# A change to a kernel

A Trainium2 kernel in Tile for eight cores. Each change is traced through the code before it is run; then its result is given, and at the end why.

## The inputs

From the reference program:

~~~python
kernel_name = 'mk_macaron_d1_jaxref_r4_137a34'
_drawn_inputs = setup_float32
def setup_float32(seed: int=0):
    np.random.seed(seed)
    _w = jnp.asarray
    def _L0_attn_setup():
        import jax, jax.numpy as jnp
        import numpy as np
        B, N, C = (4, 1370, 256)
        H, DH = (16, C // 16)
        N_ROPE = 1369
        def _rotate_half(x):
            x1, x2 = jnp.split(x, 2, axis=-1)
            return jnp.concatenate([-x2, x1], axis=-1)
        def _rope_apply(x, sin, cos):
            return x * cos + _rotate_half(x) * sin
        key = jax.random.key(0)
        ks = jax.random.split(key, 7)
        return {'x': jax.random.normal(ks[0], (B, N, C), dtype=jnp.float32), 'sin': jax.random.normal(ks[1], (N_ROPE, DH), dtype=jnp.float32), 'cos': jax.random.normal(ks[2], (N_ROPE, DH), dtype=jnp.float32), 'w_qkv': jax.random.normal(ks[3], (C, 3 * C), dtype=jnp.float32) * C ** (-0.5), 'b_qkv': jax.random.normal(ks[4], (3 * C,), dtype=jnp.float32) * 0.02, 'w_proj': jax.random.normal(ks[5], (C, C), dtype=jnp.float32) * C ** (-0.5), 'b_proj': jax.random.normal(ks[6], (C,), dtype=jnp.float32) * 0.02}
    _L0_attn_in = _L0_attn_setup()
    def _L0_ffn_setup():
        import jax, jax.numpy as jnp
        import numpy as np
        B, T, D, F_FF, E, TOP_K = (8, 512, 256, 1024, 8, 2)
        CAP_FACTOR = 1.25
        key = jax.random.key(0)
        ks = jax.random.split(key, 7)
        s = 0.02
        return {'x': jax.random.normal(ks[0], (B, T, D), dtype=jnp.float32), 'w_router': jax.random.normal(ks[1], (D, E), dtype=jnp.float32) * s, 'b_router': jnp.zeros((E,), dtype=jnp.float32), 'w1': jax.random.normal(ks[2], (E, D, F_FF), dtype=jnp.float32) * s, 'b1': jnp.zeros((E, F_FF), dtype=jnp.float32), 'w2': jax.random.normal(ks[3], (E, F_FF, D), dtype=jnp.float32) * s, 'b2': jnp.zeros((E, D), dtype=jnp.float32)}
    _L0_ffn_in = _L0_ffn_setup()
    _d = {'L0_attn_x': _L0_attn_in['x'], 'L0_attn_sin': _L0_attn_in['sin'], 'L0_attn_cos': _L0_attn_in['cos'], 'L0_attn_w_qkv': _L0_attn_in['w_qkv'], 'L0_attn_b_qkv': _L0_attn_in['b_qkv'], 'L0_attn_w_proj': _L0_attn_in['w_proj'], 'L0_attn_b_proj': _L0_attn_in['b_proj'], 'L0_ffn_w_router': _L0_ffn_in['w_router'], 'L0_ffn_b_router': _L0_ffn_in['b_router'], 'L0_ffn_w1': _L0_ffn_in['w1'], 'L0_ffn_b1': _L0_ffn_in['b1'], 'L0_ffn_w2': _L0_ffn_in['w2'], 'L0_ffn_b2': _L0_ffn_in['b2']}
    _x0 = _d['L0_attn_x']
    _d['L0_attn_x'] = jax.random.normal(jax.random.fold_in(jax.random.key(0), 1), (2, 2048, 256), dtype=_x0.dtype)
    del _x0
    return _d
def setup_float32(seed=0):
    import zlib
    import numpy as np
    out = dict(_drawn_inputs(seed))
    spreads = {'L0_ffn_b_router': (0.0, 0.1), 'L0_ffn_b1': (0.0, 0.318), 'L0_ffn_b2': (0.0, 0.1)}
    factors = {}
    for name, (base, spread) in spreads.items():
        noise = np.random.default_rng([zlib.crc32(name.encode()), seed]).standard_normal(out[name].shape)
        drawn = base * np.exp(spread * noise) if base else spread * noise
        out[name] = jnp.asarray(drawn.astype(out[name].dtype))
    for name, factor in factors.items():
        out[name] = (out[name] * factor).astype(out[name].dtype)
    return out
def setup_inputs():
    return {k: jnp.asarray(v).astype(jnp.bfloat16) for k, v in setup_float32(0).items()}
~~~

## The kernel

This version passes the check below.

~~~python
import numpy as np
import ml_dtypes
import concourse.bass as bass
from concourse import mybir
from concourse.kernels.custom_comms.mesh import tile_mesh_allgather_device, tile_mesh_alltoall_device
BF = mybir.dt.bfloat16
F32 = mybir.dt.float32
U32 = mybir.dt.uint32
ALU = mybir.AluOpType
ACTF = mybir.ActivationFunctionType
AX = mybir.AxisListType
GROUPS = [list(range(8))]
CAP = 640
def input_shard_spec():
    return {}
NS = 112
ENG_PE = mybir.EngineType.PE
def _consts():
    p = np.arange(128)
    ident = np.eye(128)
    ustrict = (p[:, None] < p[None, :]).astype(np.float32)
    ones = np.ones((128, 128))
    perm = ((p[:, None] == p[None, :] + 16) & (p[None, :] % 32 < 16)).astype(np.float32)
    return np.concatenate([ident, ustrict, ones, perm], axis=1).astype(ml_dtypes.bfloat16)
def kernel(tc, ins, outs):
    nc = tc.nc
    x, out = ins["L0_attn_x"][:], outs[0][:]
    V, A, P, T, SP = nc.vector, nc.scalar, nc.gpsimd, nc.tensor, nc.sync
    pid = nc.sync.partition_id()
    cb_d = nc.inline_tensor(_consts(), name="cbf")
    sm_d = nc.inline_tensor(np.tile(np.arange(8.0), (128, 4)).astype(np.float32), name="cio8")
    iota_d = nc.inline_tensor(np.repeat(np.arange(1.0, NS + 1), 8)[None, :].astype(ml_dtypes.bfloat16), name="ciota")
    pre_d = nc.inline_tensor(np.concatenate([np.ones((679, 16)), np.zeros((679, 16))], axis=1).astype(ml_dtypes.bfloat16), name="cpre")
    mk_d = nc.inline_tensor((np.arange(8)[None, :] < np.arange(8)[:, None]).astype(ml_dtypes.bfloat16), name="mkc")
    with (
        tc.sbuf_pool(name="w", bufs=1) as wp,
        tc.sbuf_pool(name="sb", bufs=1) as sb,
        tc.sbuf_pool(name="rot", bufs=2) as rp,
        tc.sbuf_pool(name="pp", bufs=4) as ppool,
        tc.psum_pool(name="big", bufs=3) as big,
        tc.psum_pool(name="acc", bufs=2) as accp,
        tc.tile_pool(name="dram", bufs=1, space=bass.MemoryType.DRAM) as dp,
        tc.manual_schedule(engines={ENG_PE, mybir.EngineType.SP}),
    ):
        def ps_big(dtype=F32):
            return big.tile([128, 1024], dtype, name="psb", tag="big")
        def ps_acc():
            return accp.tile([128, 512], F32, name="psa", tag="acc")
        xb = sb.tile([128, 4, 256], BF, name="xb")
        xv = x.rearrange("b n d -> (b n) d").rearrange("(i p c) d -> c p i d", c=8, p=128)
        SP.dma_start(out=xb[:], in_=xv[bass.ds(pid, 1)].squeeze(0))
        wrb = wp.tile([128, 2, 8], BF, name="wrb")
        A.dma_start(out=wrb[:], in_=ins["L0_ffn_w_router"][:].rearrange("(k p) e -> p k e", p=128))
        cb = wp.tile([128, 512], BF, name="cb")
        A.dma_start(out=cb[:], in_=cb_d[:, :])
        ident, ustrict, ones, perm = (cb[:, k * 128:(k + 1) * 128] for k in range(4))
        brt = wp.tile([128, 8], BF, name="brt")
        A.dma_start(out=brt[:], in_=ins["L0_ffn_b_router"][:].partition_broadcast(128))
        io8 = wp.tile([128, 32], F32, name="io8")
        A.dma_start(out=io8[:], in_=sm_d[:, :])
        iota8 = io8[:].rearrange("p (i e) -> p i e", e=8)
        maskc = wp.tile([128, 8], BF, name="maskc")
        SP.dma_start(out=maskc[:], in_=mk_d[bass.ds(pid, 1), :].squeeze(0).partition_broadcast(128))
        iotaE = wp.tile([128, NS, 8], BF, name="iotaE")
        SP.dma_start(out=iotaE[:].rearrange("p s e -> p (s e)"), in_=iota_d[0, :].partition_broadcast(128))
        w1all = wp.tile([128, 8, 2, 1024], BF, name="w1all")
        w2all = wp.tile([128, 8, 8, 256], BF, name="w2all")
        w1t = [w1all[:, e] for e in range(8)]
        w2t = [w2all[:, e] for e in range(8)]
        def load_expert(e, gate=None):
            d = SP.dma_start(out=w1t[e], in_=ins["L0_ffn_w1"][e].rearrange("(k p) f -> p k f", p=128))
            if gate is not None:
                tc.add_manual_dep(d.ins, gate.ins.name, mybir.DependencyInfo(mybir.DependencyClass.Sync, mybir.DependencyReason.DATA), reason="weights behind the choice exchange")
            SP.dma_start(out=w2t[e], in_=ins["L0_ffn_w2"][e].rearrange("(c p) d -> p c d", p=128))
        b1r = wp.tile([64, 128], BF, name="b1r")
        b2t = wp.tile([128, 8, 256], BF, name="b2t")
        wqkv = wp.tile([128, 2, 768], BF, name="wqkv")
        bqkv = wp.tile([1, 768], BF, name="bqkv")
        bpt = wp.tile([1, 256], BF, name="bpt")
        wpj = wp.tile([128, 4, 256], BF, name="wpj")
        csd = dp.tile([2048, 32], BF, name="csd")
        csn = wp.tile([128, 2, 32], BF, name="csn")
        SP.dma_start(out=b1r[:], in_=ins["L0_ffn_b1"][:].rearrange("e (c f) -> (e c) f", c=8))
        load_expert(0)
        SP.dma_start(out=b2t[:].rearrange("p e d -> p (e d)"), in_=ins["L0_ffn_b2"][:].rearrange("e d -> (e d)").partition_broadcast(128))
        def qkv_loads():
            SP.dma_start(out=wqkv[:], in_=ins["L0_attn_w_qkv"][:].rearrange("(k p) f -> p k f", p=128))
            SP.dma_start(out=bqkv[:], in_=ins["L0_attn_b_qkv"][:].unsqueeze(0))
            SP.dma_start(out=csd[0:679, :], in_=pre_d[:, :])
            SP.dma_start(out=csd[679:2048, 0:16], in_=ins["L0_attn_cos"][:, :])
            SP.dma_start(out=csd[679:2048, 16:32], in_=ins["L0_attn_sin"][:, :])
        def late_loads(gate):
            for e in range(1, 8):
                load_expert(e, gate)
                gate = None
                if e == 3:
                    qkv_loads()
            csv = csd[:, :].rearrange("(u p c) s -> c p u s", p=128, c=8)
            SP.dma_start(out=csn[:], in_=csv[bass.ds(pid, 1)].squeeze(0))
            SP.dma_start(out=bpt[:], in_=ins["L0_attn_b_proj"][:].unsqueeze(0))
            wpv = ins["L0_attn_w_proj"][:].rearrange("(g h d) c -> h d g c", g=4, h=4)
            for h in range(4):
                SP.dma_start(out=wpj[32 * h:32 * h + 16, :, :], in_=wpv[h])
        mhalf = wp.tile([128, 4], F32, name="mhalf")
        P.memset(mhalf[:], -0.5)
        P.memset(wpj[:], 0.0)
        v1all = sb.tile([128, 2, 8, 4, 32], BF, name="v1all")
        P.memset(v1all[:], 1.0)
        SS = sb.tile([128, 8192], BF, name="SS")
        S, Sw = (SS[:, o_:o_ + 4096].rearrange("p (i s e) -> p i s e", i=4, e=8) for o_ in (0, 4096))
        P.memset(Sw[:, :, NS:128, :], 0.0)
        def warm(n, src):
            w = ps_big()
            for _ in range(n):
                T.matmul(w[:, 0:512], lhsT=src[:, 0:128], rhs=src[:, 0:512], start=True, stop=True)
        pcs0 = ps_acc()
        for k in range(2):
            T.matmul(pcs0[:, 0:8], lhsT=ones, rhs=wrb[:, k, :], start=(k == 0), stop=(k == 1))
        wc = wp.tile([128, 2, 8], F32, name="wc")
        V.scalar_tensor_tensor(out=wc[:], in0=pcs0[:, 0:8].unsqueeze(1).to_broadcast([128, 2, 8]), scalar=-1.0 / 256, in1=wrb[:], op0=ALU.mult, op1=ALU.add)
        wch = wp.tile([128, 2, 8], BF, name="wch")
        V.tensor_copy(out=wch[:], in_=wc[:])
        wcl = wp.tile([128, 2, 8], BF, name="wcl")
        V.tensor_tensor(out=wcl[:], in0=wc[:], in1=wch[:], op=ALU.subtract)
        def stats(src, i, mv):
            st = rp.tile([128, 6], F32, name="st", tag="st")
            V.bn_stats(out=st[:], in_=src[:, i, :])
            V.bn_aggr(out=mv[:, i, :], in_=st[:])
        def rstd(mv, rs, sl):
            n = len(range(*sl.indices(4)))
            P.tensor_scalar(out=rs[:, sl], in0=mv[:, sl, 1], scalar1=1e-5, scalar2=None, op0=ALU.add)
            P.tensor_tensor(out=rs[:, sl], in0=rs[:, sl], in1=mhalf[:, 0:n], op=ALU.pow)
        class St:
            pass
        def alloc_state(nm):
            s = St()
            for n_, sh, dt_ in (("mv", [128, 4, 2], F32), ("rs", [128, 4], F32), ("lg", [128, 4, 8], F32), ("mx", [128, 4, 8], F32), ("ix", [128, 4, 8], U32),
                                ("ixf", [128, 4, 2], F32), ("m0", [128, 4, 8], BF), ("m1", [128, 4, 8], BF), ("mm", [128, 4, 8], BF),
                                ("gt", [128, 4, 8], F32), ("gs", [128, 4], F32), ("xn", [128, 4, 256], BF), ("lo", [128, 4, 256], BF), ("hi", [128, 4, 256], BF)):
                setattr(s, n_, sb.tile(sh, dt_, name=n_ + nm, tag=n_))
            return s
        def front(s, src, tl, split):
            n = len(tl)
            sl = slice(tl[0], tl[-1] + 1, tl[1] - tl[0])
            if split:
                for i in tl:
                    A.copy(out=s.hi[:, i, :], in_=src[:, i, :])
                    P.tensor_tensor(out=s.lo[:, i, :], in0=src[:, i, :], in1=s.hi[:, i, :], op=ALU.subtract)
                parts = [(s.hi, (wch, wcl)), (s.lo, (wch,))]
            else:
                parts = [(src, (wch, wcl))]
            xts = []
            for pi, (sx, ws_) in enumerate(parts):
                pt = ps_big(BF)
                for j, i in enumerate(tl):
                    for k in range(2):
                        T.transpose(out=pt[:, (j * 2 + k) * 128:(j * 2 + k + 1) * 128], in_=sx[:, i, k * 128:(k + 1) * 128], identity=ident)
                xt = sb.tile([128, n * 256], BF, name="xt", tag=f"xt{n}{pi}")
                h_ = n * 128
                A.copy(out=xt[:, 0:h_], in_=pt[:, 0:h_])
                A.copy(out=xt[:, h_:2 * h_], in_=pt[:, h_:2 * h_])
                xts.append(xt)
            for i in tl:
                stats(src, i, s.mv)
            rstd(s.mv, s.rs, sl)
            pl = ps_acc()
            for j in range(n):
                seq = [(xt, w_, k) for xt, (_, ws_) in zip(xts, parts) for w_ in ws_ for k in range(2)]
                for q, (xt, w_, k) in enumerate(seq):
                    T.matmul(pl[:, j * 8:(j + 1) * 8], lhsT=xt[:, (j * 2 + k) * 128:(j * 2 + k + 1) * 128], rhs=w_[:, k, :], start=(q == 0), stop=(q == len(seq) - 1))
            lg, mx, ix = s.lg, s.mx, s.ix
            sh = [128, n, 8]
            V.tensor_tensor(out=lg[:, sl, :], in0=pl[:, 0:8 * n].rearrange("p (i e) -> p i e", e=8), in1=s.rs[:, sl].unsqueeze(2).to_broadcast(sh), op=ALU.mult)
            V.tensor_tensor(out=lg[:, sl, :], in0=lg[:, sl, :], in1=brt[:].unsqueeze(1).to_broadcast(sh), op=ALU.add)
            for i in tl:
                V.max(out=mx[:, i, :], in_=lg[:, i, :])
                V.max_index(out=ix[:, i, :], in_max=mx[:, i, :], in_values=lg[:, i, :])
            V.tensor_copy(out=s.ixf[:, sl, :], in_=ix[:, sl, 0:2])
            V.tensor_tensor(out=s.m0[:, sl, :], in0=iota8[:, 0:n, :], in1=s.ixf[:, sl, 0:1].to_broadcast(sh), op=ALU.is_equal)
            V.tensor_tensor(out=s.m1[:, sl, :], in0=iota8[:, 0:n, :], in1=s.ixf[:, sl, 1:2].to_broadcast(sh), op=ALU.is_equal)
            V.tensor_tensor(out=s.mm[:, sl, :], in0=s.m0[:, sl, :], in1=s.m1[:, sl, :], op=ALU.add)
            return xts[0]
        def side(s, src, tl):
            n = len(tl)
            sl = slice(tl[0], tl[-1] + 1, tl[1] - tl[0])
            sh = [128, n, 8]
            for i in tl:
                V.tensor_scalar(out=s.xn[:, i, :], in0=src[:, i, :], scalar1=s.mv[:, i, 0:1], scalar2=s.rs[:, i:i + 1], op0=ALU.subtract, op1=ALU.mult)
            V.tensor_tensor(out=s.gt[:, sl, :], in0=s.lg[:, sl, :], in1=s.mx[:, sl, 0:1].to_broadcast(sh), op=ALU.subtract)
            A.activation(out=s.gt[:, sl, :], in_=s.gt[:, sl, :], func=ACTF.Exp)
            V.tensor_reduce(out=s.gs[:, sl], in_=s.gt[:, sl, :], axis=AX.X, op=ALU.add)
            V.reciprocal(out=s.gs[:, sl], in_=s.gs[:, sl])
            V.tensor_tensor(out=s.gt[:, sl, :], in0=s.gt[:, sl, :], in1=s.gs[:, sl].unsqueeze(2).to_broadcast(sh), op=ALU.mult)
        def build_s(key):
            for i in range(4):
                V.tensor_tensor(out=S[:, i, 0:NS], in0=iotaE[:], in1=key[:, i:i + 1, :].to_broadcast([128, NS, 8]), op=ALU.is_equal)
        ovf = [None]
        def flag_value(kmx):
            pf = ps_big(BF)
            T.transpose(out=pf[0:1, 0:128], in_=kmx[:], identity=ident)
            fl = sb.tile([1, 2], F32, name="fl", tag="fl")
            V.tensor_reduce(out=fl[:, 0:1], in_=pf[0:1, 0:128], axis=AX.X, op=ALU.max)
            V.tensor_scalar(out=fl[:, 1:2], in0=fl[:, 0:1], scalar1=NS + 0.5, scalar2=None, op0=ALU.is_gt)
            fi = sb.tile([1, 1], mybir.dt.int32, name="fi", tag="fi")
            V.tensor_copy(out=fi[:], in_=fl[:, 1:2])
            ovf[0] = nc.values_load(fi[0:1, 0:1], min_val=0, max_val=1)
        def experts(xn, wb, dst, src, hooks={}):
            bufT = sb.tile([128, 2, 8, NS], BF, name="bufT", tag="bufT")
            hs = NS // 2
            pbs = [ps_big(), ps_big()]
            for i in range(4):
                for k in range(2):
                    for hf in range(2):
                        T.matmul(pbs[k][:, hf * 512:hf * 512 + hs * 8], lhsT=xn[:, i, k * 128:(k + 1) * 128], rhs=S[:, i, hf * hs:(hf + 1) * hs, :].rearrange("p s e -> p (s e)"), start=(i == 0), stop=(i == 3))
            for k in range(2):
                for hf in range(2):
                    o_, i_ = bufT[:, k, :, hf * hs:(hf + 1) * hs].rearrange("p e s -> p s e"), pbs[k][:, hf * 512:hf * 512 + hs * 8].rearrange("p (s e) -> p s e", e=8)
                    if k == 0:
                        V.tensor_copy(out=o_, in_=i_)
                    else:
                        A.copy(out=o_, in_=i_)
            for i in range(4):
                (V if i < 2 else P).tensor_tensor(out=Sw[:, i, 0:NS], in0=S[:, i, 0:NS], in1=wb[:, i:i + 1, :].to_broadcast([128, NS, 8]), op=ALU.mult)
            ST = sb.tile([128, 4, 8, 128], BF, name="ST", tag="ST")
            def st_build(i):
                pst = ps_big(BF)
                for e in range(8):
                    T.transpose(out=pst[:, e * 128:(e + 1) * 128], in_=Sw[:, i, :, e], identity=ident)
                if i % 2 == 0:
                    V.tensor_copy(out=ST[:NS, i], in_=pst[:NS].rearrange("p (e t) -> p e t", e=8))
                else:
                    A.copy(out=ST[:NS, i], in_=pst[:NS].rearrange("p (e t) -> p e t", e=8))
            hsb, gl = {}, {}
            def w1_stage(e):
                h = ps_big()
                hv = h[:].rearrange("p (c s) -> p c s", s=128)
                hsb[e] = rp.tile([128, 8, NS], F32, name="hsb", tag="hsb")
                gl[e] = rp.tile([128, 8, NS], BF, name="gl", tag="gl")
                for c in range(8):
                    for k in range(2):
                        T.matmul(hv[:, c, 0:NS], lhsT=w1t[e][:, k, c * 128:(c + 1) * 128], rhs=bufT[:, k, e, :], start=(k == 0), stop=(k == 1))
                for q in range(2):
                    V.tensor_tensor(out=hsb[e][:, 4 * q:4 * q + 4, :], in0=hv[:, 4 * q:4 * q + 4, 0:NS], in1=b1c[:, e * 8 + 4 * q:e * 8 + 4 * q + 4].unsqueeze(2).to_broadcast([128, 4, NS]), op=ALU.add)
                    last_gelu[0] = A.activation(out=gl[e][:, 4 * q:4 * q + 4, :], in_=hsb[e][:, 4 * q:4 * q + 4, :], func=ACTF.Gelu)
            w1_stage(0)
            w1_stage(1)
            st_build(0)
            st_build(1)
            st_build(2)
            st_build(3)
            y = [ps_acc(), ps_acc()]
            obs = {}
            def w2_stage(e):
                o = ps_big()
                for c in range(8):
                    T.matmul(o[:NS, 0:256], lhsT=gl[e][:, c, :], rhs=w2t[e][:, c, :], start=(c == 0), stop=(c == 7))
                obs[e] = rp.tile([128, 256], BF, name="ob", tag="ob")
                V.tensor_tensor(out=obs[e][:NS], in0=o[:NS, 0:256], in1=b2t[:NS, e, :], op=ALU.add)
            def comb(e):
                for i in (0, 2, 1, 3):
                    T.matmul(y[i % 2][:, (i // 2) * 256:(i // 2) * 256 + 256], lhsT=ST[:NS, i, e, :], rhs=obs[e][:NS], start=(e == 0 and i < 2), stop=(e == 7), skip_group_check=True)
            for e in range(8):
                if e >= 1 and e + 1 < 8:
                    w1_stage(e + 1)
                if e in hooks:
                    hooks[e]()
                w2_stage(e)
                if e:
                    comb(e - 1)
            comb(7)
            for hf in range(2):
                V.tensor_tensor(out=dst[:, hf::2, :], in0=src[:, hf::2, :], in1=y[hf][:].rearrange("p (i d) -> p i d", d=256), op=ALU.add)
        def one_expert(e, xn, keyf, wb, dst):
            ks = rp.tile([128, 4], BF, name="ks", tag="ks")
            V.tensor_copy(out=ks[:], in_=keyf[:, :, bass.ds(e, 1)].squeeze(2))
            kw_ = rp.tile([128, 4], BF, name="kw", tag="kw")
            V.tensor_copy(out=kw_[:], in_=wb[:, :, bass.ds(e, 1)].squeeze(2))
            w1s = SS[:, 1024:3072].rearrange("p (k f) -> p k f", k=2)
            V.tensor_copy(out=w1s, in_=w1all[:, bass.ds(e, 1)].squeeze(1))
            w2s = SS[:, 3072:5120].rearrange("p (c f) -> p c f", c=8)
            V.tensor_copy(out=w2s, in_=w2all[:, bass.ds(e, 1)].squeeze(1))
            b1s = sb.tile([128, 8], F32, name="b1s", tag="b1s")
            V.tensor_copy(out=b1s[:], in_=b1c[:].rearrange("p (e c) -> p e c", c=8)[:, bass.ds(e, 1)].squeeze(1))
            b2s = SS[:, 6912:7168]
            V.tensor_copy(out=b2s, in_=b2t[:, bass.ds(e, 1)].squeeze(1))
            Se = SS[:, 0:1024].rearrange("p (w i s) -> p w i s", w=2, i=4)
            V.memset(Se, 0.0)
            V.tensor_tensor(out=Se[:, 0, :, 0:NS], in0=iotaE[:, :, 0].unsqueeze(1).to_broadcast([128, 4, NS]), in1=ks[:].unsqueeze(2).to_broadcast([128, 4, NS]), op=ALU.is_equal)
            V.tensor_tensor(out=Se[:, 1, :, 0:NS], in0=Se[:, 0, :, 0:NS], in1=kw_[:].unsqueeze(2).to_broadcast([128, 4, NS]), op=ALU.mult)
            pb = ps_big()
            for k in range(2):
                for i in range(4):
                    T.matmul(pb[:, k * 512:k * 512 + 128], lhsT=xn[:, i, k * 128:(k + 1) * 128], rhs=Se[:, 0, i, :], start=(i == 0), stop=(i == 3))
            be = SS[:, 6656:6912].rearrange("p (k s) -> p k s", k=2)
            V.tensor_copy(out=be, in_=pb[:].rearrange("p (k s) -> p k s", k=2)[:, :, 0:128])
            pst = accp.tile([128, 1024], BF, name="psst", tag="acc")
            for i in range(4):
                T.transpose(out=pst[:, i * 128:(i + 1) * 128], in_=Se[:, 1, i, :], identity=ident)
            STe = SS[:, 6144:6656].rearrange("p (i t) -> p i t", i=4)
            V.tensor_copy(out=STe, in_=pst[:, 0:512].rearrange("p (i t) -> p i t", i=4))
            h = ps_big()
            hv = h[:].rearrange("p (c s) -> p c s", s=128)
            for c in range(8):
                for k in range(2):
                    T.matmul(hv[:, c, :], lhsT=w1s[:, k, c * 128:(c + 1) * 128], rhs=be[:, k, :], start=(k == 0), stop=(k == 1))
            ge = SS[:, 5120:6144].rearrange("p (c s) -> p c s", c=8)
            for c in range(8):
                A.activation(out=ge[:, c, :], in_=hv[:, c, :], func=ACTF.Gelu, bias=b1s[:, c:c + 1])
            o = ps_big()
            for c in range(8):
                T.matmul(o[:, 0:256], lhsT=ge[:, c, :], rhs=w2s[:, c, :], start=(c == 0), stop=(c == 7))
            oe = rp.tile([128, 256], BF, name="ob", tag="ob")
            V.tensor_tensor(out=oe[:], in0=o[:, 0:256], in1=b2s, op=ALU.add)
            for i in range(4):
                py = ps_acc()
                T.matmul(py[:, 0:256], lhsT=STe[:, i, :], rhs=oe[:], start=True, stop=True)
                V.tensor_tensor(out=dst[:, i, :], in0=dst[:, i, :], in1=py[:, 0:256], op=ALU.add)
        def ffn(s, src, dst, nm, last_tl, warm_src, after_recv=None, post=None, mid=lambda: None, **kw):
            mm, gt, gs, xn = s.mm, s.gt, s.gs, s.xn
            mall = sb.tile([128, 8, 32], BF, name="mall", tag="mall")
            tile_mesh_allgather_device(tc, mall[:], mm[:].rearrange("p i e -> p (i e)"), "R p f -> S p R f", replica_groups=GROUPS)
            side(s, src, last_tl)
            A.preload_act_table(ACTF.Gelu)
            rhs2 = sb.tile([128, 4, 16], BF, name="rhs2", tag="rhs2")
            V.tensor_copy(out=rhs2[:, :, 8:16], in_=mm[:])
            warm(14, warm_src)
            with nc.allow_low_precision(reason="small integer counts, exact in bf16"):
                gate = V.tensor_reduce(out=rhs2[:, :, 0:8], in_=mall[:].rearrange("p c (i e) -> p i e c", e=8), axis=AX.X, op=ALU.add)
            if after_recv:
                after_recv(gate)
            mym = sb.tile([128, 8, 32], BF, name="mym", tag="mym")
            P.tensor_tensor(out=mym[:], in0=mall[:], in1=maskc[:].unsqueeze(2).to_broadcast([128, 8, 32]), op=ALU.mult)
            pp = ps_acc()
            r2 = rhs2[:].rearrange("p i e -> p (i e)")
            T.matmul(pp[:, 0:64], lhsT=ustrict, rhs=r2, start=True, stop=False, skip_group_check=True)
            T.matmul(pp[:, 16:64], lhsT=ones, rhs=r2[:, 0:48], start=False, stop=False, skip_group_check=True)
            T.matmul(pp[:, 32:64], lhsT=ones, rhs=r2[:, 0:32], start=False, stop=False, skip_group_check=True)
            T.matmul(pp[:, 48:64], lhsT=ones, rhs=r2[:, 0:16], start=False, stop=False, skip_group_check=True)
            ppv = pp[:, 0:64].rearrange("p (i e) -> p i e", e=16)
            for c in range(8):
                T.matmul(ppv[:, :, 0:8], lhsT=ident, rhs=mym[:, c, :].rearrange("p (i e) -> p i e", e=8), start=False, stop=(c == 7), skip_group_check=True)
            warm(4, warm_src)
            kp = sb.tile([128, 4, 8], F32, name="kp", tag="kp")
            V.scalar_tensor_tensor(out=kp[:], in0=ppv[:, :, 0:8], scalar=CAP - 0.5, in1=mm[:], op0=ALU.is_lt, op1=ALU.mult)
            key = sb.tile([128, 4, 8], BF, name="key", tag="key")
            V.scalar_tensor_tensor(out=key[:], in0=ppv[:, :, 8:16], scalar=1.0, in1=kp[:], op0=ALU.add, op1=ALU.mult)
            keyf = sb.tile([128, 4, 8], F32, name="keyf", tag="keyf")
            build_s(key)
            V.scalar_tensor_tensor(out=keyf[:], in0=ppv[:, :, 8:16], scalar=1.0, in1=kp[:], op0=ALU.add, op1=ALU.mult)
            W = sb.tile([128, 4, 8], F32, name="W", tag="W")
            V.tensor_tensor(out=W[:], in0=gt[:], in1=kp[:], op=ALU.mult)
            V.tensor_reduce(out=gs[:], in_=W[:], axis=AX.X, op=ALU.add)
            V.tensor_scalar(out=gs[:], in0=gs[:], scalar1=1e-6, scalar2=None, op0=ALU.max)
            V.reciprocal(out=gs[:], in_=gs[:])
            wb = sb.tile([128, 4, 8], BF, name="wb", tag="wb")
            V.scalar_tensor_tensor(out=wb[:], in0=W[:], scalar=0.5, in1=gs[:].unsqueeze(2).to_broadcast([128, 4, 8]), op0=ALU.mult, op1=ALU.mult)
            def flag_part():
                kmx = sb.tile([128, 1], BF, name="kmx", tag="kmx")
                V.tensor_reduce(out=kmx[:], in_=key[:].rearrange("p i e -> p (i e)"), axis=AX.X, op=ALU.max)
                return kmx
            kmx = flag_part()
            experts(xn, wb, dst, src, hooks={0: lambda: flag_value(kmx), 7: mid}, **kw)
            with tc.If(ovf[0] != 0):
                with tc.For_i(0, 4):
                    V.tensor_scalar(out=keyf[:], in0=keyf[:], scalar1=float(-NS), scalar2=None, op0=ALU.add)
                    with tc.For_i(0, 8) as e:
                        one_expert(e, xn, keyf, wb, dst)
                P.memset(Sw[:, :, NS:128, :], 0.0)
            if post:
                post()
        last_gelu = [None]
        sa = alloc_state("a")
        x1 = sb.tile([128, 4, 256], F32, name="x1")
        xta = front(sa, xb, [0, 1, 2, 3], False)
        b1c = wp.tile([128, 64], F32, name="b1c")
        pb1 = ps_big(BF)
        T.transpose(out=pb1[:, 0:64], in_=b1r[:], identity=ident[0:64, 0:64])
        V.tensor_copy(out=b1c[:], in_=pb1[:, 0:64])
        wqk = wp.tile([128, 2, 4, 128], BF, name="wqk")
        wqr = wp.tile([128, 2, 4, 128], BF, name="wqr")
        bqk = wp.tile([1, 4, 128], BF, name="bqk")
        bqr = wp.tile([1, 4, 128], BF, name="bqr")
        csr = wp.tile([128, 2, 2, 8, 16], BF, name="csr")
        bcol = wp.tile([128, 8], F32, name="bcol")
        cst = wp.tile([128, 2, 256], BF, name="cst")
        def regroup(dst, dstr, src):
            for g in range(4):
                s = src.rearrange("p (q g h d) -> p g h q d", q=2, g=4, h=4)[:, g]
                d = dst[:, g].rearrange("p (h q d) -> p h q d", h=4, q=2)
                r = dstr[:, g].rearrange("p (h q d) -> p h q d", h=4, q=2)
                P.tensor_copy(out=d, in_=s)
                P.tensor_copy(out=r[:, :, :, 8:16], in_=s[:, :, :, 0:8])
                P.tensor_scalar(out=r[:, :, :, 0:8], in0=s[:, :, :, 8:16], scalar1=-1.0, scalar2=None, op0=ALU.mult)
        def qkv_prep_pool(gate):
            late_loads(gate)
            for k in range(2):
                regroup(wqk[:, k], wqr[:, k], wqkv[:, k, 0:512])
            regroup(bqk, bqr, bqkv[:, 0:512])
            P.tensor_copy(out=csr[:], in_=csn[:].rearrange("p u (s d) -> p u s d", s=2).unsqueeze(3).to_broadcast([128, 2, 2, 8, 16]))
        def qkv_prep_pe():
            pbias = ps_big()
            for g in range(4):
                T.matmul(pbias[:, g:g + 1], lhsT=bqk[0:1, g, :], rhs=ones[0:1, 0:1], start=True, stop=True)
                T.matmul(pbias[:, 4 + g:5 + g], lhsT=bqr[0:1, g, :], rhs=ones[0:1, 0:1], start=True, stop=True)
            for s_ in range(2):
                for u in range(2):
                    T.matmul(pbias[:, 512 + (s_ * 2 + u) * 128:512 + (s_ * 2 + u + 1) * 128], lhsT=csr[:, u, s_].rearrange("p a d -> p (a d)"), rhs=ident, start=True, stop=True)
            A.copy(out=bcol[:], in_=pbias[:, 0:8])
            A.copy(out=cst[:], in_=pbias[:, 512:1024].rearrange("p (s j) -> p s j", s=2))
        mv1 = sb.tile([128, 4, 2], F32, name="mv1")
        rs1 = sb.tile([128, 4], F32, name="rs1")
        xn1 = sb.tile([128, 4, 256], BF, name="xn1", tag="hi")
        xnT = sb.tile([128, 2, 2, 256], BF, name="xnT", tag="lo")
        snd, rcv, kz, v1 = [], [], [], []
        for u in range(2):
            snd.append(sb.tile([128, 8, 192], BF, name=f"snd{u}"))
            rcv.append(sb.tile([128, 8, 192], BF, name=f"rcv{u}"))
            kz.append(sb.tile([128, 8, 128], BF, name=f"kz{u}"))
            v1.append(v1all[:, u])
        def ln_stats(u):
            for i in (u, u + 2):
                stats(x1, i, mv1)
            rstd(mv1, rs1, slice(u, 4, 2))
        def ln_post():
            with tc.manual_schedule(engines={mybir.EngineType.DVE}):
                ln_stats(0)
                ln_stats(1)
                for i in (0, 2, 1, 3):
                    V.tensor_scalar(out=xn1[:, i, :], in0=x1[:, i, :], scalar1=mv1[:, i, 0:1], scalar2=rs1[:, i:i + 1], op0=ALU.subtract, op1=ALU.mult)
        def tr_pair(u):
            ptb = ps_big(BF)
            for b in range(2):
                for k in range(2):
                    T.transpose(out=ptb[:, k * 256 + b * 128:k * 256 + (b + 1) * 128], in_=xn1[:, 2 * b + u, k * 128:(k + 1) * 128], identity=ident)
            A.copy(out=xnT[:, u], in_=ptb[:, 0:512].rearrange("p (k t) -> p k t", k=2))
        def qkv_pair(u):
            for gp in range(2):
                pq = ps_big()
                for gg in range(2):
                    g = gp * 2 + gg
                    for w_, o_ in ((wqk, 0), (wqr, 256)):
                        for k in range(2):
                            T.matmul(pq[:, gg * 512 + o_:gg * 512 + o_ + 256], lhsT=w_[:, k, g, :], rhs=xnT[:, u, k, :], start=(k == 0), stop=(k == 1))
                qa = rp.tile([128, 2, 2, 128], BF, name="qa", tag="qa")
                qr = rp.tile([128, 2, 2, 128], BF, name="qr", tag="qr")
                pqv = pq[:].rearrange("p (g w b j) -> p g w b j", g=2, w=2, b=2)
                cv = [cst[:, w:w + 1, u * 128:(u + 1) * 128] for w in range(2)]
                for gg in range(2):
                    g = gp * 2 + gg
                    A.activation(out=qa[:, gg], in_=pqv[:, gg, 0], func=ACTF.Identity, bias=bcol[:, g:g + 1])
                    V.scalar_tensor_tensor(out=qr[:, gg], in0=pqv[:, gg, 1], scalar=bcol[:, 4 + g:5 + g], in1=cv[1].to_broadcast([128, 2, 128]), op0=ALU.add, op1=ALU.mult)
                V.tensor_tensor(out=qa[:].rearrange("p g b j -> p (g b) j"), in0=qa[:].rearrange("p g b j -> p (g b) j"), in1=cv[0].to_broadcast([128, 4, 128]), op=ALU.mult)
                V.tensor_tensor(out=snd[u][:].rearrange("p (b g) f -> p g b f", b=2)[:, gp * 2:gp * 2 + 2, :, 0:128], in0=qa[:], in1=qr[:], op=ALU.add)
                if gp == 0:
                    pv = ps_acc()
                    for b in range(2):
                        T.matmul(pv[:, b * 256:(b + 1) * 256], lhsT=ones[0:1, :], rhs=bqkv[0:1, 512:768], start=(b == 0), stop=False, skip_group_check=True)
                        for k in range(2):
                            T.matmul(pv[:, b * 256:(b + 1) * 256], lhsT=xnT[:, u, k, b * 128:(b + 1) * 128], rhs=wqkv[:, k, 512:768], start=False, stop=(k == 1), skip_group_check=True)
                    A.copy(out=snd[u][:].rearrange("p (b g) f -> p b g f", b=2)[:, :, :, 128:192], in_=pv[:].rearrange("p (b g d) -> p b g d", b=2, g=4))
            tile_mesh_alltoall_device(tc, rcv[u][:], snd[u][:], replica_groups=GROUPS)
            P.tensor_copy(out=v1[u][:, :, :, 0:16], in_=rcv[u][:, :, 128:192].rearrange("p r (a d) -> p r a d", d=16))
        def kz_pair(u):
            pk = ps_big()
            for q in range(2):
                T.matmul(pk[:, q * 512:(q + 1) * 512], lhsT=perm, rhs=rcv[u][:, q * 4:q * 4 + 4, 0:128], start=True, stop=True)
                (V.tensor_copy if u else A.copy)(out=kz[u][:, q * 4:q * 4 + 4, :], in_=pk[:, q * 512:(q + 1) * 512].rearrange("p (r j) -> p r j", r=4))
        ffn(sa, xb, x1, "a", [0, 1, 2, 3], xta, after_recv=qkv_prep_pool, post=ln_post, mid=qkv_prep_pe)
        pl_ = A.preload_act_table_set("natural_log_exp_and_others")
        tc.add_manual_dep(pl_.ins, last_gelu[0].ins.name, mybir.DependencyInfo(mybir.DependencyClass.Sync, mybir.DependencyReason.DATA), reason="table switch after the last gelu")
        warm(10, xta)
        tr_pair(0)
        warm(2, xta)
        qkv_pair(0)
        tr_pair(1)
        qkv_pair(1)
        with tc.high_priority(offset=200):
            kz_pair(0)
        ro = sb.tile([128, 8, 256], BF, name="ro")
        x2 = sb.tile([128, 4, 256], F32, name="x2")
        sc_ = alloc_state("c")
        oaccs = {}
        def qk_stage(qb, kt):
            u, r = kt // 8, kt % 8
            scs = [ps_big(), ps_big()]
            for h in range(4):
                T.matmul(scs[h // 2][:, (h % 2) * 512:(h % 2 + 1) * 512], lhsT=kz[u][32 * h:32 * h + 32, r, :],
                         rhs=rcv[qb // 2][32 * h:32 * h + 32, :, (qb % 2) * 64:(qb % 2 + 1) * 64], start=True, stop=True)
            pes = []
            for pr in range(2):
                pe = ppool.tile([128, 1024], BF, name="pe", tag="pe")
                A.activation(out=pe[:], in_=scs[pr][:], func=ACTF.Exp, scale=0.25)
                pes.append(pe)
            return pes
        def pv_stage(qb, kt, pes):
            u, r = kt // 8, kt % 8
            if kt == 0:
                oaccs[qb] = ps_acc()
            for h in range(4):
                T.matmul(oaccs[qb][32 * h:32 * h + 32, :], lhsT=v1[u][:, r, h, :], rhs=pes[h // 2][:, (h % 2) * 512:(h % 2 + 1) * 512],
                         start=(kt == 0), stop=(kt == 15), skip_group_check=True)
        def normalise(qb):
            os_ = rp.tile([128, 16, 32], F32, name="os", tag="os")
            V.transpose(out=os_[:].rearrange("p a b -> p (a b)"), in_=oaccs[qb][:])
            rd = rp.tile([128, 16], F32, name="rd", tag="rd")
            V.reciprocal(out=rd[:], in_=os_[:, :, 16])
            oq = rp.tile([128, 16, 32], BF, name="oq", tag="oq")
            V.tensor_tensor(out=oq[:], in0=os_[:], in1=rd[:].unsqueeze(2).to_broadcast([128, 16, 32]), op=ALU.mult)
            on = rp.tile([128, 8, 64], BF, name="on", tag="on")
            V.transpose(out=on[:].rearrange("p r j -> p (r j)"), in_=oq[:].rearrange("p a b -> p (a b)"))
            tile_mesh_alltoall_device(tc, ro[:, :, qb * 64:(qb + 1) * 64], on[:], replica_groups=GROUPS)
        def proj(u):
            for b in range(2):
                i = 2 * b + u
                pj = ps_acc()
                T.matmul(pj[:, 0:256], lhsT=ones[0:1, :], rhs=bpt[:], start=True, stop=False)
                for g in range(4):
                    T.matmul(pj[:, 0:256], lhsT=ro[:, b * 4 + g, u * 128:(u + 1) * 128], rhs=wpj[:, g, :], start=False, stop=(g == 3))
                V.tensor_tensor(out=x2[:, i, :], in0=x1[:, i, :], in1=pj[:, 0:256], op=ALU.add)
        steps = [(qb, kt) for qb in range(4) for kt in range(16)]
        prev = None
        for (qb, kt) in steps:
            pes = qk_stage(qb, kt)
            if prev is not None:
                pv_stage(*prev)
                if prev[1] == 15:
                    normalise(prev[0])
            if (qb, kt) == (0, 5):
                kz_pair(1)
            if (qb, kt) == (2, 8):
                proj(0)
            if (qb, kt) == (2, 11):
                xtc = front(sc_, x2, [0, 2], True)
                side(sc_, x2, [0, 2])
            prev = (qb, kt, pes)
        pv_stage(*prev)
        normalise(3)
        warm(7, xta)
        proj(1)
        warm(3, xta)
        xtd = front(sc_, x2, [1, 3], True)
        ob = sb.tile([128, 4, 256], BF, name="outb")
        ffn(sc_, x2, ob, "c", [1, 3], xta)
        oall = SS[:].rearrange("p (r f) -> p r f", r=8)
        ov = out.rearrange("b n d -> (b n) d").rearrange("(i p c) d -> i p c d", c=8, p=128)
        for i in range(4):
            tile_mesh_allgather_device(tc, oall[:, :, i * 256:(i + 1) * 256], ob[:, i, :], "R p f -> S p R f", replica_groups=GROUPS)
            (SP if i % 2 == 0 else A).dma_start(out=ov[i], in_=oall[:, :, i * 256:(i + 1) * 256])
~~~

## The check

Each version is built for the chip and then run in the instruction-level simulator with its race detector on. The run must end, and the outputs must be finite and agree with the reference within bounds. A version can fail by a data race, a semaphore race, a deadlock, NaN or inf, wrong values, a read of memory that it has not written, or a refusal by the build. The simulator fills memory that was never written with NaN and refuses most reads of bytes that still belong to an earlier tile. Tile gives a tile its slot at its first write; tiles of one tag take their slots in the order in which the code first writes them, while other ready work may be reordered; a deadlock over slots is found when the kernel is built.

## Change 1, to the kernel above

~~~diff
--- before.py
+++ after.py
@@ -14,6 +14,7 @@
 def input_shard_spec():
     return {}
 NS = 112
+SAFE = (75.0 * 4.0) ** 2
 ENG_PE = mybir.EngineType.PE
 def _consts():
     p = np.arange(128)
@@ -21,14 +22,18 @@
     ustrict = (p[:, None] < p[None, :]).astype(np.float32)
     ones = np.ones((128, 128))
     perm = ((p[:, None] == p[None, :] + 16) & (p[None, :] % 32 < 16)).astype(np.float32)
-    return np.concatenate([ident, ustrict, ones, perm], axis=1).astype(ml_dtypes.bfloat16)
+    bsel = np.zeros((128, 8))
+    for r in range(128):
+        bsel[r, (r // 32) + (0 if r % 32 < 16 else 4)] = 1.0
+    return np.concatenate([ident, ustrict, ones, perm, bsel], axis=1).astype(ml_dtypes.bfloat16)
 def kernel(tc, ins, outs):
     nc = tc.nc
     x, out = ins["L0_attn_x"][:], outs[0][:]
     V, A, P, T, SP = nc.vector, nc.scalar, nc.gpsimd, nc.tensor, nc.sync
     pid = nc.sync.partition_id()
     cb_d = nc.inline_tensor(_consts(), name="cbf")
-    sm_d = nc.inline_tensor(np.tile(np.arange(8.0), (128, 4)).astype(np.float32), name="cio8")
+    rows = np.arange(128) % 32
+    sm_d = nc.inline_tensor(np.concatenate([np.tile(np.arange(8.0), (128, 4)), np.eye(128)[:, 0:8], (rows < 16)[:, None], ((rows == 16) | (rows == 17))[:, None]], axis=1).astype(np.float32), name="cio8")
     iota_d = nc.inline_tensor(np.repeat(np.arange(1.0, NS + 1), 8)[None, :].astype(ml_dtypes.bfloat16), name="ciota")
     pre_d = nc.inline_tensor(np.concatenate([np.ones((679, 16)), np.zeros((679, 16))], axis=1).astype(ml_dtypes.bfloat16), name="cpre")
     mk_d = nc.inline_tensor((np.arange(8)[None, :] < np.arange(8)[:, None]).astype(ml_dtypes.bfloat16), name="mkc")
@@ -51,14 +56,16 @@
         SP.dma_start(out=xb[:], in_=xv[bass.ds(pid, 1)].squeeze(0))
         wrb = wp.tile([128, 2, 8], BF, name="wrb")
         A.dma_start(out=wrb[:], in_=ins["L0_ffn_w_router"][:].rearrange("(k p) e -> p k e", p=128))
-        cb = wp.tile([128, 512], BF, name="cb")
+        cb = wp.tile([128, 520], BF, name="cb")
         A.dma_start(out=cb[:], in_=cb_d[:, :])
         ident, ustrict, ones, perm = (cb[:, k * 128:(k + 1) * 128] for k in range(4))
+        bsel = cb[:, 512:520]
         brt = wp.tile([128, 8], BF, name="brt")
         A.dma_start(out=brt[:], in_=ins["L0_ffn_b_router"][:].partition_broadcast(128))
-        io8 = wp.tile([128, 32], F32, name="io8")
+        io8 = wp.tile([128, 42], F32, name="io8")
         A.dma_start(out=io8[:], in_=sm_d[:, :])
-        iota8 = io8[:].rearrange("p (i e) -> p i e", e=8)
+        iota8 = io8[:, 0:32].rearrange("p (i e) -> p i e", e=8)
+        id8f, qrows, mrows = io8[0:8, 32:40], io8[:, 40:41], io8[:, 41:42]
         maskc = wp.tile([128, 8], BF, name="maskc")
         SP.dma_start(out=maskc[:], in_=mk_d[bass.ds(pid, 1), :].squeeze(0).partition_broadcast(128))
         iotaE = wp.tile([128, NS, 8], BF, name="iotaE")
@@ -480,18 +487,96 @@
         x2 = sb.tile([128, 4, 256], F32, name="x2")
         sc_ = alloc_state("c")
         oaccs = {}
+        def qk_mm(scs, kcol, q):
+            for h in range(4):
+                T.matmul(scs[h // 2][:, (h % 2) * 512:(h % 2 + 1) * 512], lhsT=kcol[32 * h:32 * h + 32, :], rhs=q[32 * h:32 * h + 32], start=True, stop=True)
+        def queries(qb):
+            return rcv[qb // 2][:, :, (qb % 2) * 64:(qb % 2 + 1) * 64]
         def qk_stage(qb, kt):
-            u, r = kt // 8, kt % 8
             scs = [ps_big(), ps_big()]
-            for h in range(4):
-                T.matmul(scs[h // 2][:, (h % 2) * 512:(h % 2 + 1) * 512], lhsT=kz[u][32 * h:32 * h + 32, r, :],
-                         rhs=rcv[qb // 2][32 * h:32 * h + 32, :, (qb % 2) * 64:(qb % 2 + 1) * 64], start=True, stop=True)
+            qk_mm(scs, kz[kt // 8][:, kt % 8, :], queries(qb))
+            return scs
+        def exp_stage(scs):
             pes = []
             for pr in range(2):
                 pe = ppool.tile([128, 1024], BF, name="pe", tag="pe")
                 A.activation(out=pe[:], in_=scs[pr][:], func=ACTF.Exp, scale=0.25)
                 pes.append(pe)
             return pes
+        sq = SS[:, 0:2048].rearrange("p (u r j) -> p u r j", u=2, r=8)
+        nm = sb.tile([8, 5], F32, name="nm")
+        def norm_chunk(c):
+            pn = ps_acc()
+            T.matmul(pn[0:8, :], lhsT=bsel, rhs=sq[:, c // 2, (c % 2) * 4:(c % 2) * 4 + 4, :], start=True, stop=True)
+            V.tensor_reduce(out=nm[:, c:c + 1], in_=pn[0:8, :], axis=AX.X, op=ALU.max)
+        def norm_flag():
+            V.tensor_reduce(out=nm[:, 4:5], in_=nm[:, 0:4], axis=AX.X, op=ALU.max)
+            pn = ps_acc()
+            T.matmul(pn[0:1, 0:8], lhsT=nm[:, 4:5], rhs=id8f, start=True, stop=True)
+            nr = sb.tile([1, 14], F32, name="nr")
+            V.tensor_copy(out=nr[:, 0:8], in_=pn[0:1, 0:8])
+            V.tensor_tensor(out=nr[:, 8:12], in0=nr[:, 0:4], in1=nr[:, 4:8], op=ALU.mult)
+            V.tensor_reduce(out=nr[:, 12:13], in_=nr[:, 8:12], axis=AX.X, op=ALU.max)
+            V.tensor_scalar(out=nr[:, 13:14], in0=nr[:, 12:13], scalar1=SAFE, scalar2=None, op0=ALU.is_le)
+            ni = sb.tile([1, 1], mybir.dt.int32, name="ni")
+            V.tensor_copy(out=ni[:], in_=nr[:, 13:14])
+            return nc.values_load(ni[0:1, 0:1], min_val=0, max_val=1)
+        def true_max(scs_next):
+            M = sb.tile([128, 2, 8, 4], F32, name="M")
+            with tc.For_i(0, 8) as r:
+                qs = rp.tile([128, 2, 128], BF, name="qs", tag="qs")
+                mt = rp.tile([128, 2, 4, 2], F32, name="mt", tag="mt")
+                for u in range(2):
+                    V.tensor_copy(out=qs[:, u], in_=rcv[u][:, bass.ds(r, 1), 0:128].squeeze(1))
+                for u in range(2):
+                    for h in range(4):
+                        for c in range(2):
+                            pm = ps_big()
+                            for q in range(2):
+                                T.matmul(pm[:, q * 512:(q + 1) * 512], lhsT=qs[32 * h:32 * h + 32, u, :], rhs=kz[c][32 * h:32 * h + 32, q * 4:q * 4 + 4, :], start=True, stop=True)
+                            V.tensor_reduce(out=mt[:, u, h, c:c + 1], in_=pm[:], axis=AX.X, op=ALU.max)
+                    V.tensor_tensor(out=M[:, u, bass.ds(r, 1), :].squeeze(1), in0=mt[:, u, :, 0], in1=mt[:, u, :, 1], op=ALU.max)
+            Mh = sb.tile([128, 2, 8, 4], BF, name="Mh")
+            Ml = sb.tile([128, 2, 8, 4], BF, name="Ml")
+            V.tensor_scalar(out=Mh[:], in0=M[:], scalar1=-1.0, scalar2=None, op0=ALU.mult)
+            V.scalar_tensor_tensor(out=Ml[:], in0=M[:], scalar=-1.0, in1=Mh[:], op0=ALU.mult, op1=ALU.subtract)
+            Mx = SS[:, 2048:4096].rearrange("p (u r h d) -> p u r h d", u=2, r=8, h=4)
+            V.memset(SS[:, 2048:4096], 0.0)
+            for u in range(2):
+                V.tensor_copy(out=Mx[:, u, :, :, 16], in_=Mh[:, u])
+                V.tensor_copy(out=Mx[:, u, :, :, 17], in_=Ml[:, u])
+            for u in range(2):
+                for hf in range(2):
+                    pst = accp.tile([128, 1024], BF, name="psst", tag="acc")
+                    for q in range(4):
+                        T.transpose(out=pst[:, q * 128:(q + 1) * 128], in_=Mx[:, u, hf * 4 + q].rearrange("p h d -> p (h d)"), identity=ident)
+                    rv = rcv[u][:, hf * 4:hf * 4 + 4, 0:128]
+                    V.scalar_tensor_tensor(out=rv, in0=rv, scalar=qrows, in1=pst[:, 0:512].rearrange("p (r j) -> p r j", r=4), op0=ALU.mult, op1=ALU.add)
+                V.tensor_scalar(out=kz[u][:], in0=kz[u][:], scalar1=mrows, scalar2=None, op0=ALU.add)
+            asb = rp.tile([128, 16, 32], F32, name="os", tag="os")
+            av = asb[:].rearrange("p a b -> p (a b)")
+            V.memset(av, 0.0)
+            with tc.For_i(0, 8) as r:
+                ks_ = rp.tile([128, 2, 128], BF, name="qs", tag="qs")
+                vs_ = rp.tile([128, 2, 4, 32], BF, name="vs", tag="vs")
+                for u in range(2):
+                    V.tensor_copy(out=ks_[:, u], in_=kz[u][:, bass.ds(r, 1), :].squeeze(1))
+                    V.tensor_copy(out=vs_[:, u], in_=v1[u][:, bass.ds(r, 1)].squeeze(1))
+                pa = ps_acc()
+                for u in range(2):
+                    for pr in range(2):
+                        sc = ps_big()
+                        pe = ppool.tile([128, 1024], BF, name="pe", tag="pe")
+                        for hh in range(2):
+                            h = pr * 2 + hh
+                            T.matmul(sc[:, hh * 512:(hh + 1) * 512], lhsT=ks_[32 * h:32 * h + 32, u, :], rhs=queries(0)[32 * h:32 * h + 32], start=True, stop=True)
+                        A.activation(out=pe[:], in_=sc[:], func=ACTF.Exp, scale=0.25)
+                        for hh in range(2):
+                            h = pr * 2 + hh
+                            T.matmul(pa[32 * h:32 * h + 32, :], lhsT=vs_[:, u, h, :], rhs=pe[:, hh * 512:(hh + 1) * 512], start=(u == 0), stop=(u == 1), skip_group_check=True)
+                V.tensor_tensor(out=av, in0=av, in1=pa[:], op=ALU.add)
+            V.tensor_copy(out=oaccs[0][:], in_=av)
+            qk_mm(scs_next, kz[0][:, 0, :], queries(1))
         def pv_stage(qb, kt, pes):
             u, r = kt // 8, kt % 8
             if kt == 0:
@@ -520,13 +605,27 @@
         steps = [(qb, kt) for qb in range(4) for kt in range(16)]
         prev = None
         for (qb, kt) in steps:
-            pes = qk_stage(qb, kt)
-            if prev is not None:
+            scs = qk_stage(qb, kt)
+            if (qb, kt) == (1, 0):
                 pv_stage(*prev)
-                if prev[1] == 15:
-                    normalise(prev[0])
+                with tc.If(safe == 0):
+                    true_max(scs)
+                pes = exp_stage(scs)
+                normalise(0)
+            else:
+                pes = exp_stage(scs)
+                if prev is not None:
+                    pv_stage(*prev)
+                    if prev[1] == 15:
+                        normalise(prev[0])
+            if qb == 0 and 8 <= kt < 12:
+                norm_chunk(kt - 8)
+            if (qb, kt) == (0, 13):
+                safe = norm_flag()
             if (qb, kt) == (0, 5):
                 kz_pair(1)
+                for u in range(2):
+                    P.tensor_tensor(out=sq[:, u], in0=rcv[u][:, :, 0:128], in1=rcv[u][:, :, 0:128], op=ALU.mult)
             if (qb, kt) == (2, 8):
                 proj(0)
             if (qb, kt) == (2, 11):
~~~

### Trace

1. The hunks in order.
 - `SAFE` = 300² = 90000. `_consts` gains `bsel` [128, 8], so `cb` becomes 520 wide; `sm_d` gains an 8-wide identity and two row masks, so `io8` becomes 42 wide.
 - `qk_stage` is split into `qk_mm`, `queries`, `qk_stage` and `exp_stage`.
 - New `sq` lies in `SS[:, 0:2048]`; new `nm` [8, 5]; `norm_chunk` and `norm_flag` use tag "acc".
 - New `true_max` writes `rcv`, `kz`, `SS[:, 2048:4096]`, `oaccs[0]` and the next scores, under tags "big", "acc", "qs", "mt", "vs", "os", "pe".
 - The step loop gains a conditional at (1, 0), norm chunks at (0, 8) to (0, 11), the flag at (0, 13) and squares at (0, 5).

2. Constants. `np.concatenate` of four 128-wide blocks and `bsel` gives 520 columns, matching the tile. In `sm_d`, 32 + 8 + 1 + 1 = 42. `iota8` now slices `io8[:, 0:32]`, so its `e=8` split still gives four groups. `id8f` is rows 0 to 7 of columns 32:40, the 8×8 identity. All bytes arrive by the existing two loads.

3. Is `sq` overwriting live bytes of `SS`? `S` is columns 0:4096 and `Sw` 4096:8192. The first feed-forward has finished with `S` by then, since x1 feeds the queries. The second one's `build_s` rewrites `S[:, i, 0:NS]`, and `experts` reads only slots below 112 of `S`. The zero padding that must survive is `Sw[:, :, NS:128, :]`, untouched by `sq` or `Mx` (2048:4096). The later `oall` view is written after everything. Tile tracks these overlaps on one tile, so orders hold.

4. Norm path, by hand. `sq[:, u]` is [128, 8, 128], filled on GpSimd from `rcv[u][:, :, 0:128]`, SBUF to SBUF, legal. Chunk 0 reads u = 0, r 0:4 (512 columns); chunk 2 reads u = 1, r 0:4; chunk 3 reads u = 1, r 4:8. Output `pn[0:8, :]` is one 2 KiB bank. `nm[:, c]` is written for c = 0..3 before `nm[:, 4:5]` reduces them. Row r of `bsel` sends r % 32 < 16 to r // 32 (queries) and the rest to 4 + r // 32 (keys), agreeing with `perm`, which shifts rows 16..31 down to keys. The fp32 matmul with K = 8, M = 1, N = 8 turns the column to a row: `pn[0, j] = nm[j, 4]`. Then four products, a max, `is_le`, an int cast: all of `nr` 0:14 is written before being read.

5. Can the "acc" tag (2 slots) jam? `oaccs[0]` is first written in step (0, 1) and is held until `normalise(0)`. Each chunk's `pn` takes the other slot and ends with its reduce. The chunk reduces wait only on PE and `sq`, never on a later acc tile. `norm_flag` takes that slot at (0, 13) and frees it. `oaccs[1]` comes in step (1, 1), after the conditional. In `true_max`, `psst` and `pa` each need one slot at a time. No cycle.

6. Can "big" (3 slots) jam? At (1, 0) `qk_stage` holds two; `pm` and `sc` in `true_max` take the third one at a time, each released by its reduce or exp. The (0, 15) scores were consumed by `exp_stage` at that step. `scs_next` are the same two tiles rewritten at the end, so no new slot. Of "pe" (4 slots), the (0, 15) pair is read by `pv_stage(*prev)` ahead of the conditional, leaving room.
 PSUM total is 3 × 2 banks + 2 = 8, unchanged.

7. Does the issue order of the loop change otherwise? Old: qk, exp, pv, normalise. The else branch keeps that. At (1, 0): qk, pv of (0, 15), conditional, exp, normalise(0). `normalise(0)` therefore reads `oaccs[0]` after both writers. `safe` is assigned at (0, 13), before (1, 0). `prev = (qb, kt, pes)` still finds `pes` in both branches.

8. Which way does the conditional go? Normalised x through w_qkv gives unit-variance q; cos and sin are unit normals, so a rotated component has heavy, Laplace-like tails with mean square 2. A 16-wide squared norm has mean near 32, and the maximum over 8192 token-heads is around 200. The product is near 40000, below 90000, so `safe` = 1 is likely on every core and the body is skipped. The original without any maximum passes, so exp stays finite there.

9. If a core did enter, is the body right? Loop r = 0: `qs` takes both halves' queries and keys; the matmul over 32 rows sees zeros in `kz` rows 16..31 since `perm` columns there are zero. `pm` [128 queries, 1024 keys] is reduced to `mt[:, u, h, c]`; the max of c = 0, 1 goes to `M[:, u, r, :]`; r = 7 fills the last. `Mh + Ml` = −M in two bf16 parts, at d = 16, 17 of `Mx`. The transpose puts them on rows 32h + 16, 17; `qrows` zeroes the other key rows of `rcv`, and `mrows` puts 1 into `kz` there. Scores become s − M. The second loop recomputes block 0 in full, `av` starting at zero, with u = 0 starting and u = 1 ending each quadrant's group. The copy into `oaccs[0]` is 4-byte PSUM output, legal. `qk_mm` then redoes the (1, 0) scores.

10. Is building that body a danger? `M` is created ahead of the inner loop but first written inside it by a dynamic slice, and read after it. Its tag has one slot and no rival, so no slot wait can arise; whether the builder dislikes that placement is not shown. Nested loops inside a conditional already occur in `ffn`. Vector operands: `scalar_tensor_tensor` has one PSUM input, `pst`, which the Trainium skill's PSUM page permits, with its limit at one.

11. Space. Growth per partition: cb 16, io8 40, nm 20, M 256, Mh and Ml 256, nr 56, ni 4, and twice 512 + 64 + 512 for "qs", "mt", "vs": about 2.8 KB plus padding. The listed tiles come to near 200,000 bytes against about 208 KiB (212,992) usable in the Trainium skill's SBUF page. Buffers inside the mesh helpers are not printed, so the total cannot be closed exactly; the margin looks adequate.

12. Weighing: no certain fault emerged. The riskiest new access is the rewriting of `scs` and `oaccs[0]` inside the conditional, closed by tile tracking and by `exp_stage` and `normalise(0)` coming after it. What remains is the builder's handling of `M` and of space. The forecast is that it passes.

Verdict before the run: it passes the check (chance of passing: 73 in 100).

### Result

The version deadlocked.

~~~text
concourse.bass_interp.DeadlockException: Deadlock detected!
Tile psb_1369 (needed by I-1353, BassTileLoopBlock from kernel.py::526) is waiting for a slot of tag 'big' of pool 'big' (bufs=3); only 2 of that tag's slots are held (by psb_1341, psb_1342), but this control-flow block can't start until as many are free as its body uses.
If the tiles on a line above must be live at the same time, raise bufs= for their tag or give some of them another tag.
Core 0 deadlocked waiting for tile slot psb_1369 (space=PSUM, bytes=524288, tag=Some("big_big_109")) in instruction I-1353
Core 0, ins I-1437, InstTensorScalarPtr from kernel.py::541 deadlocked waiting for instruction I-1434, InstTensorTensor from kernel.py::538 to complete in instruction I-1437
Core 0, ins I-1437, InstTensorScalarPtr from kernel.py::541 deadlocked waiting for instruction I-1401, InstTensorTensor from kernel.py::538 to complete in instruction I-1437
Core 0, ins I-1438, InstTensorScalarPtr from kernel.py::542 deadlocked waiting for instruction I-1437, InstTensorScalarPtr from kernel.py::541 to complete in instruction I-1438
Core 0, ins I-1438, InstTensorScalarPtr from kernel.py::542 deadlocked waiting for instruction I-1434, InstTensorTensor from kernel.py::538 to complete in instruction I-1438
Core 0, ins I-1438, InstTensorScalarPtr from kernel.py::542 deadlocked waiting for instruction I-1401, InstTensorTensor from kernel.py::538 to complete in instruction I-1438
Core 0, ins I-1440, InstTensorCopy from kernel.py::546 deadlocked waiting for instruction I-1437, InstTensorScalarPtr from kernel.py::541 to complete in instruction I-1440
Core 0, ins I-1441, InstTensorCopy from kernel.py::547 deadlocked waiting for instruction I-1438, InstTensorScalarPtr from kernel.py::542 to complete in instruction I-1441
Core 0, ins I-1442, InstTensorCopy from kernel.py::546 deadlocked waiting for instruction I-1437, InstTensorScalarPtr from kernel.py::541 to complete in instruction I-1442
[cut]
~~~

## Trying a fix

The message says that the loop block at 526 cannot start: `psb_1369`, tag 'big', finds `psb_1341` and `psb_1342` holding two of three slots, and a block needs free at once as many as its body uses. Counting back from `M`'s update (538) and `Mh`, `Ml` (541, 542), 526 is the first `tc.For_i(0, 8)` in `true_max`. The held pair is `scs`, needed by `exp_stage` afterwards. `pm = ps_big()` makes 16 tiles per pass, so turns on one slot, as step 6 assumes, do not suffice. `sc = ps_big()` repeats the slip; `psst` and `pa` draw on 'acc' beside held `oaccs[0]`. The message is cut. The body must need no PSUM slot: `scs_next` and `oaccs[0]` are rewritten at its end anyway, so they can serve as scratch, whereas more bufs would exceed eight banks.

~~~diff
--- before.py
+++ after.py
@@ -524,4 +524,5 @@
         def true_max(scs_next):
             M = sb.tile([128, 2, 8, 4], F32, name="M")
+            V.memset(M[:], 0.0)
             with tc.For_i(0, 8) as r:
                 qs = rp.tile([128, 2, 128], BF, name="qs", tag="qs")
@@ -532,5 +533,5 @@
                     for h in range(4):
                         for c in range(2):
-                            pm = ps_big()
+                            pm = scs_next[c]
                             for q in range(2):
                                 T.matmul(pm[:, q * 512:(q + 1) * 512], lhsT=qs[32 * h:32 * h + 32, u, :], rhs=kz[c][32 * h:32 * h + 32, q * 4:q * 4 + 4, :], start=True, stop=True)
@@ -548,7 +549,7 @@
             for u in range(2):
                 for hf in range(2):
-                    pst = accp.tile([128, 1024], BF, name="psst", tag="acc")
+                    pst = scs_next[hf]
                     for q in range(4):
-                        T.transpose(out=pst[:, q * 128:(q + 1) * 128], in_=Mx[:, u, hf * 4 + q].rearrange("p h d -> p (h d)"), identity=ident)
+                        T.matmul(pst[:, q * 128:(q + 1) * 128], lhsT=Mx[:, u, hf * 4 + q].rearrange("p h d -> p (h d)"), rhs=ident, start=True, stop=True)
                     rv = rcv[u][:, hf * 4:hf * 4 + 4, 0:128]
                     V.scalar_tensor_tensor(out=rv, in0=rv, scalar=qrows, in1=pst[:, 0:512].rearrange("p (r j) -> p r j", r=4), op0=ALU.mult, op1=ALU.add)
@@ -563,8 +564,8 @@
                     V.tensor_copy(out=ks_[:, u], in_=kz[u][:, bass.ds(r, 1), :].squeeze(1))
                     V.tensor_copy(out=vs_[:, u], in_=v1[u][:, bass.ds(r, 1)].squeeze(1))
-                pa = ps_acc()
+                pa = oaccs[0]
                 for u in range(2):
                     for pr in range(2):
-                        sc = ps_big()
+                        sc = scs_next[pr]
                         pe = ppool.tile([128, 1024], BF, name="pe", tag="pe")
                         for hh in range(2):
~~~

The conditional now takes no slot of 'big' or 'acc'. Identity matmuls put the same exact values into fp32 scratch, and the final copy and `qk_mm` still restore both results. The memset gives `M` its slot outside the loop. Four `pe` tiles per pass equal that tag's four slots, all released beforehand. Remaining risks are the builder's treatment of outer PSUM tiles inside nested loops, and SBUF space, which the printed lines cannot close. A pass is more likely than not. Chance of passing: 72 in 100.

The patched version passed the check.

The run confirms that the build now orders the kernel and the check passes; by step 8 the body of `true_max` was probably skipped, so its numbers are likely untested, and the patched version was not run on a chip. "The body must need no PSUM slot" overstates: one 'big' and one 'acc' slot were free. The patch cures the fault by using the held `scs` and `oaccs[0]` tiles as scratch and leaving the free slots unused. The `M` memset and the 'acc' edits are not proven separately.

## Why change 1 failed

By the message's rule, this control-flow block starts only when as many slots of the tag are free as its whole body uses, so turns taken inside the body do not count. Before the change no 'big' tile was live across a conditional: in `ffn`, `experts` has used up its tiles before `tc.If(ovf[0] != 0)`, so `one_expert` finds all three slots free in time. The demand is not the bare number of tiles made: `one_expert` makes five 'acc' tiles per pass, that tag has two slots, and the kernel before the change builds.

On a chip. The build stops while the instructions are being ordered, so no program exists and nothing reaches a chip.

The trace in hindsight. Step 6 went wrong. It said that `pm` and `sc` "take the third one at a time, each released by its reduce or exp", treating a loop body like straight-line code in which each tile gets its slot at its own first write. The printed rules did not spell out a block's demand, but sixteen `ps_big()` calls in one body, with two slots pinned from outside, should have kept the question open.

Step 10 noted that nested loops in a conditional already occur in `ffn`, without noting that no 'big' tile is held across that one.

Step 5 reasoned likewise for 'acc', where `oaccs[0]` holds one of two slots; the printed part of the message does not report that tag, and the runs do not settle whether it would have failed. Step 12 ranked `M` and space as what remained. The printed part of the message names neither as a wait for a slot or for room; `M`'s update at line 538 appears only as an instruction that others wait for. Space did not stop the patched version.

To carry over. When a change puts a loop or conditional where tiles of a tag that its body does not use are live across it, compare the slots left free with what the whole body uses, not with what is live at each moment inside it. A body that makes more tiles of a tag than the tag has slots can still build when all of them are free at its start, as `one_expert` shows for 'acc'.
